# A change to a kernel

A Trainium2 kernel in Tile. Each change is traced through the code before it is run; then its result is given, and at the end why.

## The inputs

The reference program's inputs, by name, type and shape:

~~~text
x: float32 [384, 1024]
src: int32 [6528]
dst: int32 [6528]
edge_type_5: int32 [6528]
L0_gnn_edge_type_weights: float32 [4]
L0_gnn_wq: float32 [1024, 1024]
L0_gnn_bq: float32 [1024]
L0_gnn_wk: float32 [1024, 1024]
L0_gnn_bk: float32 [1024]
L0_gnn_wv: float32 [1024, 1024]
L0_gnn_bv: float32 [1024]
L0_gnn_wiq: float32 [1024, 1024]
L0_gnn_biq: float32 [1024]
L0_gnn_wik: float32 [1024, 1024]
L0_gnn_bik: float32 [1024]
L0_gnn_wiv: float32 [1024, 1024]
L0_gnn_biv: float32 [1024]
L0_gnn_wo: float32 [1024, 1024]
L0_gnn_bo: float32 [1024]
~~~

## The kernel

This version passes the check below. Lines that stand in the diff are not repeated here, as marked.

~~~python
from contextlib import ExitStack
import concourse.bass as bass
import concourse.tile as tile
from concourse import mybir
from concourse.masks import make_identity
from concourse._compat import with_exitstack
F32 = mybir.dt.float32
F32R = mybir.dt.float32r
I32 = mybir.dt.int32
F16 = mybir.dt.float16
PSC = 32768.0
BF16 = mybir.dt.bfloat16
AF = mybir.ActivationFunctionType
OP = mybir.AluOpType
AX = mybir.AxisListType
N, D, NT, KT, NP = 384, 1024, 3, 8, 8
E = 6528
EC = E // 128
CELLS = N * N
EPS = 1e-5
@with_exitstack
def gnn_kernel(ctx: ExitStack, tc: tile.TileContext, x, edges, erows, etw, wq, wk, wv, wiq, wik, wiv, wo,
               bcol, bo, out):
    nc = tc.nc
    const = ctx.enter_context(tc.tile_pool(name="const", bufs=1))
    big = ctx.enter_context(tc.tile_pool(name="big", bufs=1))
    wpool = ctx.enter_context(tc.tile_pool(name="wpool", bufs=4))
    work = ctx.enter_context(tc.tile_pool(name="work", bufs=2))
    psum = ctx.enter_context(tc.tile_pool(name="psum", bufs=2, space=bass.MemoryType.PSUM))
    dram = ctx.enter_context(tc.tile_pool(name="dram", bufs=1, space=bass.MemoryType.DRAM))
    ctx.enter_context(tc.manual_schedule())
    EB = 6
    NTAB, RNG = 3, EC // 3
    JI = [0, 1, 3, 5, 8, 11, 14, RNG]
# ... lines 35 to 41 stand in the diff
    chunks += [("iv", k) for k in range(8)] + [("k", m) for m in range(8)]
    for p in range(8):
        chunks += [("iq", p), ("ik", p)]
    chunks += [("o", k) for k in range(8)]
    W = {"v": wv, "q": wq, "k": wk, "iq": wiq, "ik": wik, "iv": wiv, "o": wo}
    raw, whl = {}, {}
    NCH = len(chunks)
    def load(w):
        if w >= NCH:
            return
        n, m = chunks[w]
        raw[w] = wpool.tile([128, D], F32, tag="raw", name="raw", bufs=4)
        nc.sync.dma_start(raw[w], W[n][m])
    def weight_scale(w):
        return {"iv": u_iv, "iq": u_iq, "o": u_o}.get(chunks[w][0])
    def split_hi(w, dst=None, dve=False):
        if w >= NCH:
            return
        if dst is None:
            t = wpool.tile([128, 2, D], F32R, tag="whl", name="whl", bufs=4)
            dst = t.rearrange("p a n -> p (a n)")
        sc = weight_scale(w)
        if sc is not None:
            dst = dst.bitcast(F16)
        whl[w] = dst[:, 0:D], dst[:, D:2 * D]
        hi = whl[w][0]
        if sc is not None:
            if dve:
                nc.vector.tensor_scalar(hi, raw[w], sc, None, op0=OP.mult)
            else:
                nc.scalar.activation(hi, raw[w], AF.Copy, scale=sc)
        elif dve:
            nc.vector.tensor_copy(hi, raw[w])
        else:
            nc.scalar.activation(hi, raw[w], AF.Copy)
    def split_lo(w, eng=None):
        if w < NCH:
            hi, lo = whl[w]
            sc = weight_scale(w)
            if sc is not None:
                nc.vector.scalar_tensor_tensor(lo, raw[w], sc, hi, op0=OP.mult, op1=OP.subtract)
# ... lines 83 to 118 stand in the diff
    G3 = gtile("g3")
    xall = G3.bitcast(F32).rearrange("p a k n -> p (a k n)")
    xt = [xall[:, t * D:(t + 1) * D] for t in range(NT)]
    xn = [xall[:, (NT + t) * D:(NT + t + 1) * D] for t in range(NT)]
    ert = work.tile([128, N], F32, tag="e", name="er", bufs=EB)
    er = ert[:, :2 * EC].bitcast(I32)
    for t in range(NT):
        nc.sync.dma_start(xt[t], x[t * 128:(t + 1) * 128, :])
    nc.sync.dma_start(er, erows)
    load(0)
    ed = const.tile([128, 3 * EC], I32, name="ed")
    nc.sync.dma_start(ed, edges)
    load(1)
    bc = const.tile([128, 48], F32, name="bc")
    nc.sync.dma_start(bc, bcol)
    ew = const.tile([128, 4], F32, name="ew")
    nc.sync.dma_start(ew, etw.partition_broadcast(128))
# ... lines 136 to 147 stand in the diff
    edge = const.tile([128, 4, EC], F32, name="edge")
    key, cnt, val = (edge[:, c, :] for c in range(3))
    idx = edge[:, 3, :].bitcast(I32)
    tmpe = ed.bitcast(F32).rearrange("p (a c) -> p a c", a=3)
    tabs = [dram.tile([CELLS + 128, 1], F32, name=f"tab{g}") for g in range(NTAB)]
    ma = const.tile([128, NT, N], F32, name="ma")
    krow = dram.tile([EC, 128], F32, name="krow")
    zero = work.tile([128, N], F32, tag="e", name="zero", bufs=EB)
    mbt = {}
    def mask_consts():
        nc.gpsimd.memset(upper, 1.0)
        nc.gpsimd.affine_select(upper, upper, pattern=[[1, 128]], compare_op=OP.is_gt, fill=0.0, base=0,
                                channel_multiplier=-1)
        nc.gpsimd.iota(dump.bitcast(I32), pattern=[[0, 1]], base=CELLS, channel_multiplier=1)
        nc.gpsimd.tensor_copy(w8[:, 8:9], dump.bitcast(I32))
        nc.gpsimd.memset(zero, 0.0)
    def mask_fill():
        nc.gpsimd.memset(ma, -3.0e38)
        for j in range(NT):
            nc.gpsimd.tensor_scalar(ma[:, j, j * 128:(j + 1) * 128], ident, 3.0e38, -3.0e38, op0=OP.mult, op1=OP.add)
    def table_clear(g):
        nc.sync.dma_start(tabs[g][:CELLS, :].rearrange("(j p m) o -> p j (m o)", p=128, m=N),
                          zero[:, None, :].to_broadcast([128, NT, N]))
    def mask_floats():
        nc.gpsimd.tensor_copy(ed.bitcast(F32), ed)
    def mask_keys():
        nc.gpsimd.tensor_scalar(tmpe[:, 0, :], tmpe[:, 0, :], float(N), None, op0=OP.mult)
        nc.gpsimd.tensor_tensor(key, tmpe[:, 0, :], tmpe[:, 1, :], OP.add)
    def softplus_a():
        nc.vector.tensor_scalar(w8[:, 0:4], ew, 0.0, None, op0=OP.max)
        nc.vector.scalar_tensor_tensor(w8[:, 4:8], ew, -1.0, ew, op0=OP.mult, op1=OP.min)
    def softplus_b():
        nc.scalar.activation(w8[:, 4:8], w8[:, 4:8], AF.Exp)
        nc.scalar.activation(w8[:, 4:8], w8[:, 4:8], AF.Ln, bias=1.0)
        nc.scalar.activation(sq, epsc, AF.Exp)
    def softplus_c():
        nc.vector.tensor_tensor(w8[:, 4:8], w8[:, 4:8], w8[:, 0:4], OP.add)
        nc.vector.tensor_scalar(w8[:, 4:8], w8[:, 4:8], 8.0, 1.0e-37, op0=OP.mult, op1=OP.max)
    def mask_values():
        t, ty = tmpe[:, 0, :], tmpe[:, 2, :]
        nc.gpsimd.tensor_scalar(val, ty, 0.0, w8[:, 7:8], op0=OP.is_equal, op1=OP.mult)
        for i in range(4):
            nc.gpsimd.tensor_scalar(t, ty, float(i + 1), w8[:, 4 + i:5 + i], op0=OP.is_equal, op1=OP.mult)
            nc.gpsimd.tensor_tensor(val, val, t, OP.add)
    krt = work.tile([128, N], F32, tag="e", name="kr", bufs=EB)
    kf = ert[:, :2 * EC]
    def key_rows():
        nc.gpsimd.tensor_copy(kf, er)
        nc.gpsimd.tensor_scalar(kf[:, :EC], kf[:, :EC], float(N), None, op0=OP.mult)
        nc.gpsimd.tensor_tensor(krt[:, :EC], kf[:, :EC], kf[:, EC:], OP.add)
        nc.sync.dma_start(krow.rearrange("c j -> (c j)").rearrange("(p e) -> p e", p=128), krt[:, :EC])
    rows = {}
    PA = 6
    sc_order = [r * RNG + j for j in range(RNG) for r in range(NTAB)]
    def parts(g):
        return [(r * RNG + g * PA, min(r * RNG + (g + 1) * PA, (r + 1) * RNG)) for r in range(NTAB)]
    krv = {}
    def key_load(g, s):
        if s == 0:
            t = work.tile([128, 2, NT, N], F32, tag="pt", name="rows")
            krv[g] = t.rearrange("p a k n -> p (a k n)")
        c0, c1 = parts(g)[s]
        dst = krv[g][:, s * PA * 128:(s * PA + c1 - c0) * 128]
        for c in range(c0, c1):
            rows[c] = krv[g][:, (s * PA + c - c0) * 128:(s * PA + c - c0 + 1) * 128]
        nc.sync.dma_start(dst, krow[c0:c1, :].rearrange("c j -> (c j)").partition_broadcast(128))
    def mask_base():
        for j in range(NT):
            d = work.tile([128, N], F32, tag="e", name="d", bufs=EB)
            nc.gpsimd.tensor_tensor(d[:, :128], ident, w8[:, 7:8].to_broadcast([128, 128]), OP.mult)
            blk = ma[:, j, j * 128:(j + 1) * 128]
            nc.gpsimd.tensor_tensor(blk, blk, d[:, :128], OP.add)
    def mask_detect(c):
        junk = work.tile([128, 128], mybir.dt.bfloat16, tag="junk", name="junk", bufs=2)
        nc.vector.scalar_tensor_tensor(junk, rows[c], key[:, c:c + 1], upper,
                                       op0=OP.is_equal, op1=OP.mult, accum_out=cnt[:, c:c + 1])
    def mask_index(j0, j1):
        k, n, i, t0 = (a.rearrange("p (r j) -> p r j", r=NTAB)[:, :, j0:j1] for a in (key, cnt, idx, tmpe[:, 0, :]))
        nc.vector.scalar_tensor_tensor(t0, n, 2.0 * CELLS, k, op0=OP.mult, op1=OP.add)
        nc.vector.tensor_scalar(i, t0, w8[:, 8:9], None, op0=OP.min)
    def mask_scatter(i):
        c = sc_order[i]
        nc.gpsimd.indirect_dma_start(out=tabs[c // RNG],
                                     out_offset=bass.IndirectOffsetOnAxis(ap=idx[:, c:c + 1], axis=0),
                                     in_=val[:, c:c + 1], in_offset=None)
    def mask_load(g):
        assert nsc[0] == EC
        if g % 2 == 0:
            mbt["t"] = work.tile([128, 2, NT, N], F32, tag="pt", name="mbs")
        mbt[g] = mbt["t"][:, g % 2, :, :]
        nc.gpsimd.dma_start(mbt[g], tabs[g][:CELLS, :].rearrange("(j p m) o -> p j (m o)", p=128, m=N))
    def mask_select(g):
        nc.vector.copy_predicated(ma, mbt[g].bitcast(I32), mbt[g])
    hT = gtile("g1")
# ... lines 242 to 248 stand in the diff
        nc.vector.bn_aggr(lnt[:, 2 * t:2 * t + 2],
                          lnt[:, 30 + 12 * t:42 + 12 * t].rearrange("p (a b) -> p a b", a=2))
        if t < 2:
            nc.scalar.mul(negm[:, t:t + 1], lnt[:, 2 * t:2 * t + 1], -1.0)
    def ln_root():
        nc.scalar.activation(root, var, AF.Sqrt, bias=epsc, scale=0.25)
        nc.scalar.activation(vq, var, AF.Identity, bias=epsc, scale=0.25)
    def ln_rstd():
        nc.vector.reciprocal(inv, root)
        nc.vector.tensor_tensor(inv, inv, vq, OP.mult)
        nc.vector.tensor_tensor(root, root, inv, OP.add)
        nc.vector.reciprocal(rstd, root)
    def ln_row():
        ps = bank("t")
        for t in range(NT):
            nc.tensor.transpose(ps[:, t * 128:(t + 1) * 128], rstd[:, t:t + 1].to_broadcast([128, 128]), ident)
        nc.scalar.activation(rrow, ps[:, :N], AF.Copy)
    def ln_sub(t, c0, c1, eng):
        src, dst = xt[t][:, c0:c1], xn[t][:, c0:c1]
        if eng is nc.scalar:
            nc.scalar.activation(dst, src, AF.Identity, bias=negm[:, t:t + 1])
        elif eng is nc.gpsimd:
            nc.gpsimd.tensor_tensor(dst, src, lnt[:, 2 * t:2 * t + 1].to_broadcast([128, c1 - c0]), OP.subtract)
        else:
            nc.vector.tensor_scalar(dst, src, lnt[:, 2 * t:2 * t + 1], None, op0=OP.subtract)
# ... lines 274 to 280 stand in the diff
            pss.append(ps)
        return pss
    def ln_hi(t, half, ps, eng=None):
        hi = hT[:, 0, half * 4:half * 4 + 4, t * 128:(t + 1) * 128]
        if eng is None:
            nc.scalar.activation(hi, ps.rearrange("p (k n) -> p k n", k=4), AF.Relu)
        else:
            eng.tensor_scalar(hi, ps.rearrange("p (k n) -> p k n", k=4), 0.0, None, op0=OP.max)
    def ln_lo(t, half, ps):
        hi = hT[:, 0, half * 4:half * 4 + 4, t * 128:(t + 1) * 128]
        lo = hT[:, 1, half * 4:half * 4 + 4, t * 128:(t + 1) * 128]
        nc.vector.scalar_tensor_tensor(lo, ps.rearrange("p (k n) -> p k n", k=4), 0.0, hi.bitcast(F32),
                                       op0=OP.max, op1=OP.subtract)
    def warm(n):
        for i in range(n):
            ps = bank("g")
            nc.tensor.transpose(ps[:, :128], ident, ident)
    mask_consts()
    warm(WARM[0])
    ln_bn(0, 0)
    ln_bn(0, 1)
    ln_mean(0)
    ln_sub(0, 0, 512, nc.scalar)
    ln_sub(0, 512, D, nc.gpsimd)
    p0 = ln_transpose(0)
    warm(WARM[1])
    ln_bn(1, 0)
    ln_bn(1, 1)
    ln_mean(1)
    ln_sub(1, 0, 512, nc.scalar)
    ln_sub(1, 512, D, nc.gpsimd)
    ln_hi(0, 0, p0[0])
    ln_hi(0, 1, p0[1])
    key_rows()
    load(2)
    load(3)
    for s in range(NTAB):
        key_load(0, s)
    ln_bn(2, 0)
    ln_bn(2, 1)
    ln_mean(2)
    ln_sub(2, 0, 512, nc.vector)
    ln_sub(2, 512, D, nc.vector)
    p1 = ln_transpose(1)
    warm(WARM[2])
    ln_hi(1, 0, p1[0])
    ln_hi(1, 1, p1[1])
    p2 = ln_transpose(2)
    t0 = wpool.tile([128, 2, D], F32R, tag="whl", name="whl", bufs=4)
    whl[0] = (t0[:, 0, :], t0[:, 1, :])
    nc.vector.tensor_copy(t0[:, 0, 0:512], raw[0][:, 0:512])
    nc.scalar.activation(t0[:, 0, 512:D], raw[0][:, 512:D], AF.Copy)
    for c in (slice(0, 512), slice(512, D)):
        nc.gpsimd.tensor_tensor(t0[:, 1, c], raw[0][:, c], t0[:, 0, c].bitcast(F32), OP.subtract)
    load(4)
    ln_hi(2, 0, p2[0], nc.vector)
    ln_hi(2, 1, p2[1])
    ln_root()
    ln_lo(0, 0, p0[0])
    ln_lo(1, 0, p1[0])
    ln_lo(2, 0, p2[0])
    ln_lo(0, 1, p0[1])
    ln_lo(1, 1, p1[1])
    ln_lo(2, 1, p2[1])
    ln_rstd()
    softplus_a()
    mask_floats()
    split(1, nc.gpsimd)
    split_hi(2)
    softplus_b()
    mask_keys()
    def mm3(ps, lhi, llo, rhi, rlo, first, last):
        nc.tensor.matmul(ps, lhi, rhi, start=first, stop=False)
        nc.tensor.matmul(ps, lhi, rlo, start=False, stop=False)
        nc.tensor.matmul(ps, llo, rhi, start=False, stop=last)
    def colmm(ps, w, src, k):
# ... lines 357 to 375 stand in the diff
            post.append(lambda: nc.vector.scalar_tensor_tensor(dst[:, 1, k, :], src[:, k, :], u, dst[:, 0, k, :],
                                                               op0=OP.mult, op1=OP.subtract))
    w = 0
    pend, post = [], []
    def flush(last=False):
        while pend:
            pend.pop(0)()
        while last and post:
            post.pop(0)()
    def slot_head(w):
        if w > 0:
            split_hi(w + 2)
        planes_of(w - 9, vT, vF, u_v)
        if w > 16:
            planes_of(w - 17, qT, qF, u_q)
        if w != 1:
            flush()
        scan_sum(w)
        bound_max(w)
        split_lo(w + 2)
        while post:
            post.pop(0)()
# ... lines 398 to 409 stand in the diff
            slot_head(w)
            ps = bank("g")
            if w == 0:
                al = (0, N)
                for a, b, ks, (n0, n1) in ((0, 0, range(KT), (0, 256)), (0, 0, range(KT), (256, N)),
                                           (1, 0, range(4), al), (0, 1, range(4), al), (1, 0, range(4, KT), al),
                                           (0, 1, range(4, KT), al)):
                    for k in ks:
                        nc.tensor.matmul(ps[:, n0:n1], whl[0][a][:, k * 128:(k + 1) * 128], src[:, b, k, n0:n1],
                                         start=(a == b == k == n0 == 0), stop=(b == 1 and k == KT - 1))
            else:
                for k in range(KT):
                    colmm(ps, w, src, k)
                    if w == 1 and k == 3:
                        ln_row()
                        flush()
                    if k == 6:
                        bounds(w)
                    if w == 26 and k == 3:
                        v2_scale()
# ... lines 430 to 436 stand in the diff
            w += 1
    def extra_v(m):
        detect(m)
    def detect(s):
        if s == 0:
            softplus_c()
            mask_values()
        if s < NTAB:
            table_clear(s)
        if 3 <= s < 6:
            key_load(1, s - 3)
        if 9 <= s < 12:
            key_load(2, s - 9)
        detects(DETECTS[s])
        if s >= 3:
            scatters(2)
        residual(s - 8)
    res = big.tile([128, NT, D], F32, tag="g5", name="res")
    xb = [res[:, t, :] for t in range(NT)]
    bob = {}
    def residual(k):
        if k == 0:
            t = work.tile([128, 2, 2, N], F32R, tag="ks", name="bot")
            bob["b"] = t.bitcast(F32).rearrange("p a k n -> p (a k n)")[:, 0:D]
            nc.sync.dma_start(bob["b"], bo.partition_broadcast(128))
        if 1 <= k < 4:
            nc.sync.dma_start(xb[k - 1], x[(k - 1) * 128:k * 128, :])
    def residual_add(i):
        y = res[:, i // 2, i % 2 * 512:i % 2 * 512 + 512]
        nc.gpsimd.tensor_tensor(y, y, bob["b"][:, i % 2 * 512:i % 2 * 512 + 512], OP.add)
    nde = [0]
    def detects(n):
        for i in range(nde[0], min(EC, nde[0] + n)):
            mask_detect(sc_order[i])
            if i + 1 == NTAB * JI[1]:
                mask_index(JI.pop(0), JI[0])
            nde[0] = i + 1
    def extra_q(m):
        if m == 5:
            mask_fill()
        detect(8 + m)
    nsc = [0]
    def scatters(n):
        for _ in range(n):
            if nsc[0] < EC:
                mask_scatter(nsc[0])
                nsc[0] += 1
    def staged(tag):
        g = gtile(tag).rearrange("p a k n -> p (a k n)")
# ... lines 486 to 497 stand in the diff
        for t in range(NT):
            for h in range(2):
                mm3(accs[t * 2 + h], vT[:, 0, k, t * 128:(t + 1) * 128], vT[:, 1, k, t * 128:(t + 1) * 128],
                    hi[:, h * 512:(h + 1) * 512], lo[:, h * 512:(h + 1) * 512], k == 0, k == KT - 1)
        bounds(w)
        detects(2)
        scatters(2)
        if k == 0:
            mask_base()
# ... lines 507 to 514 stand in the diff
        nc.vector.tensor_reduce(vmax[:, i:i + 1], accs[i], axis=AX.X, op=OP.max, apply_absolute_value=True)
    def v2_top():
        nc.vector.tensor_tensor(u_sum, u_v, u_iv, OP.mult)
        nc.vector.tensor_tensor(t_sum, t_v, t_iv, OP.mult)
        nc.vector.tensor_scalar(bias_ao, bc[:, 40:48], u_sum, None, op0=OP.mult)
        nc.vector.tensor_reduce(vmax[:, 6:7], bias_ao, axis=AX.X, op=OP.max, apply_absolute_value=True)
        nc.vector.tensor_reduce(t_v2, vmax[:, 0:7], axis=AX.X, op=OP.max)
    def v2_scale():
        ps = bank("g")
        nc.tensor.transpose(ps[:, :128], t_v2.to_broadcast([128, 128]), ident)
        power(t_v2, u_v2, ps[:, :128])
        nc.vector.tensor_scalar(bias_ao, bias_ao, u_v2, 0.5, op0=OP.mult, op1=OP.mult)
        nc.vector.scalar_tensor_tensor(t_out, t_v2, 2.0, t_sum, op0=OP.mult, op1=OP.mult)
# ... lines 528 to 536 stand in the diff
        a = accs[i].rearrange("p (a b) -> p a b", a=8)
        nc.scalar.activation(hi, a, AF.Copy, scale=u_v2)
        post.append(lambda: nc.vector.scalar_tensor_tensor(lo, a, u_v2, hi, op0=OP.mult, op1=OP.subtract))
    def extra_k(m):
        nonlocal vhl
        if m == 1:
            vhl = big.tile([128, NT, 2 * NP, 2, 64], F16, tag="g4", name="vhl")
        if m == 0:
            pend.extend((lambda i=i: v2_max(i)) for i in (3, 4))
            pend.append(v2_top)
        if m >= 2:
            pend.append(lambda: v2_evac((5, 0, 1, 2, 3, 4)[m - 2]))
        scatters(2)
        if m >= 5:
            mask_load(m - 5)
        if m >= 2:
            residual_add(m - 2)
    v2_early()
    for i in (5, 0, 1, 2):
        v2_max(i)
    kT = gtile("g2")
    proj(hT, kT, 1, extra_k)
# ... lines 559 to 591 stand in the diff
        later.clear()
        for f in todo:
            f()
    def run_tasks():
        while tasks:
            tasks.pop(0)()
    def qk_head(w):
        if pendq:
            pendq.pop(0)()
# ... lines 601 to 608 stand in the diff
        elif eng is None and now[0] >= 0:
            later.append(lambda: split_lo(w + 2))
# ... lines 611 to 624 stand in the diff
            for n in ("iq", "ik"):
                tasks.append(lambda w=w: qk_head(w))
                if now[0] < 0:
                    run_tasks()
                gps[w] = bank("g")
# ... lines 630 to 635 stand in the diff
        tasks.append(lambda: pendq.pop(0)())
# ... lines 637 to 644 stand in the diff
    oacc = {}
    KH = 4
    def wo_prep(k):
        dst = None
        if k == 4:
            otile[0] = gtile("g3").rearrange("p a k n -> p (a k n)")
        if 4 <= k < 7:
            g, b = otile[0], (k - 4) * 2048
            dst = g[:, b:b + 2048]
        split_hi(WO + k, dst, k in ODVE)
        later.append(lambda: later.append(lambda: split_lo(WO + k)))
        load(WO + k + 3)
    def omm(t, h, k, c=(0, 512)):
        hi, lo = (a[:, h * 512 + c[0]:h * 512 + c[1]] for a in whl[WO + k])
        mm3(oacc[t, h][:, c[0]:c[1]], ao[:, 0, k, t * 128:(t + 1) * 128], ao[:, 1, k, t * 128:(t + 1) * 128],
            hi, lo, k in (0, KH), k in (KH - 1, KT - 1))
    OT = [(0, 0), (0, 1), (1, 0), (1, 1), (2, 0), (2, 1)]
    OREADY = 18
    now = [-1]
    wready = [0, 0] + [99] * 6
    def ysum(a, c=(0, 512)):
        t, h = OT[a]
        y = xb[t][:, h * 512 + c[0]:h * 512 + c[1]]
        nc.vector.scalar_tensor_tensor(y, oacc[t, h][:, c[0]:c[1]], t_out, y, op0=OP.mult, op1=OP.add)
        return y
    ysums = []
    def flush_y(n=6):
        for _ in range(min(n, len(ysums))):
            ysum(ysums.pop(0))
    def fill_o():
        first = [(a, k) for c in (0, 2) for a in range(3) for k in (c, c + 1)]
        first += [(a, k) for a in range(3, 6) for k in range(KH)]
        for a, k in first:
            while now[0] < wready[k] or now[0] < 6 * k + OREADY:
                yield 0
            if k == 0:
                oacc[OT[a]] = bank("g")
            omm(*OT[a], k)
            if k == KH - 1:
                ysums.append(a)
            yield 4
        bank_step = (0, 0, 0, 49, 50)
        todo = [(a, k) for k in range(KH, 7) for a in (0, 1, 3, 4, 2)]
        while todo:
            ready = [q for q in todo if now[0] >= max(6 * q[1] + OREADY, wready[q[1]], bank_step[q[0]])]
            if not ready:
                yield 0
                continue
            a, k = ready[0]
            todo.remove(ready[0])
            if k == KH:
                oacc[OT[a]] = bank("gggss"[a])
            omm(*OT[a], k)
# ... lines 698 to 765 stand in the diff
        nc.gpsimd.tensor_tensor(ao[:, 1, p, :], aof[p], ao[:, 0, p, :], OP.subtract)
    gens = [fill_qk(), fill_o()]
    credit = [0.0]
    def fill(n):
        credit[0] += n
        while credit[0] > 0 and gens:
            try:
                c = next(gens[0])
            except StopIteration:
                gens.pop(0)
                continue
            if c == 0:
                credit[0] = 0.0
                return
            credit[0] -= c
# ... lines 781 to 822 stand in the diff
            wready[wp] = i + 3
            wp += 1
        flush_y()
    while gens:
        now[0] = 999
        fill(999)
    flush_y()
    def finish(a, c=(0, 512)):
        t, h = OT[a]
        y = ysum(a, c)
        nc.sync.dma_start(out[t * 128:(t + 1) * 128, h * 512 + c[0]:h * 512 + c[1]], y)
    for a in range(5):
# ... lines 835 to 841 stand in the diff
def kernel(x, src, dst, edge_type_5, L0_gnn_edge_type_weights, L0_gnn_wq, L0_gnn_bq, L0_gnn_wk, L0_gnn_bk,
           L0_gnn_wv, L0_gnn_bv, L0_gnn_wiq, L0_gnn_biq, L0_gnn_wik, L0_gnn_bik, L0_gnn_wiv, L0_gnn_biv,
           L0_gnn_wo, L0_gnn_bo):
    import numpy as np
    import concourse.bacc as bacc
    from concourse.bass_utils import run_bass_kernel_spmd
    def rows(w):
        return np.ascontiguousarray(np.asarray(w).reshape(8, 128, 8, 128).transpose(0, 3, 2, 1)).reshape(8, 128, 1024)
    def cols(w):
        return np.ascontiguousarray(np.asarray(w).T).reshape(8, 128, 1024)
    ins = {
        "x": np.asarray(x),
        "edges": np.ascontiguousarray(np.concatenate(
            [np.asarray(a).reshape(EC, 128).T for a in (src, dst, edge_type_5)], axis=1)),
        "erows": np.ascontiguousarray(np.concatenate([np.asarray(a).reshape(128, EC) for a in (src, dst)], axis=1)),
        "etw": np.asarray(L0_gnn_edge_type_weights),
        "wq": rows(L0_gnn_wq), "wk": rows(L0_gnn_wk), "wv": rows(L0_gnn_wv),
        "wiq": rows(L0_gnn_wiq), "wik": rows(L0_gnn_wik),
        "wiv": cols(L0_gnn_wiv), "wo": cols(L0_gnn_wo),
        "bcol": np.ascontiguousarray(np.concatenate(
            [np.asarray(b).reshape(8, 128).T for b in (L0_gnn_bq, L0_gnn_bk, L0_gnn_bv, L0_gnn_biq, L0_gnn_bik, L0_gnn_biv)],
            axis=1)),
        "bo": np.asarray(L0_gnn_bo),
    }
    nc = bacc.Bacc("TRN2", target_bir_lowering=False, num_devices=1)
    arrays, args = {}, []
    for name, a in ins.items():
        arrays[f"in_{name}_dram"] = a
        args.append(nc.dram_tensor(f"in_{name}_dram", a.shape, mybir.dt.from_np(a.dtype), kind="ExternalInput").ap())
    args.append(nc.dram_tensor("out_0_dram", (N, D), F32, kind="ExternalOutput").ap())
    with tile.TileContext(nc) as tc:
        gnn_kernel(tc, *args)
    r = run_bass_kernel_spmd(nc, [arrays], core_ids=[0])
    return r.results[0]["out_0_dram"]
~~~

## The check

Each version is built for the chip and then run in the instruction-level simulator with its race detector on. The run must end, and the outputs must be finite and agree with the reference within bounds. A version can fail by a data race, a semaphore race, a deadlock, NaN or inf, wrong values, a read of memory that it has not written, or a refusal by the build. The simulator fills memory that was never written with NaN and refuses most reads of bytes that still belong to an earlier tile. Tile gives a tile its slot at its first write; tiles of one tag take their slots in the order in which the code first writes them, while other ready work may be reordered; a deadlock over slots is found when the kernel is built.

## Change 1, to the kernel above

~~~diff
--- before.py
+++ after.py
@@ -35,7 +35,7 @@
     WARM = (24,2,0)
     DETECTS = (0, 3, 6, 2, 2, 2, 4, 4, 4, 2, 2, 2, 2, 2, 2, 2)
     def bank(tag):
-        return psum.tile([128, 512], F32, tag=tag, name=tag, bufs={"g": 3, "a": 1}.get(tag, 2))
+        return psum.tile([128, 512], F32, tag=tag, name=tag, bufs={"g": 3, "s": 3}.get(tag, 1))
     def gtile(tag):
         return big.tile([128, 2, KT, N], F32R, tag=tag, name=tag)
     chunks = [("v", m) for m in range(8)] + [("q", m) for m in range(8)]
@@ -83,36 +83,59 @@
             else:
                 (eng or nc.vector).tensor_tensor(lo, raw[w], hi.bitcast(F32), OP.subtract)
     scan = big.tile([128, 3, D], F32, tag="g4", name="scan")
-    SCANS = [("iv", i + 3, i + 5) for i in range(8)] + [("iq", i + 13, i + 15) for i in range(8)]
-    SCANS += [("o", i + 25, i + 27) for i in range(8)]
+    SCANS = [("iv", i + 3, 1) for i in range(8)] + [("iq", i + 13, 1) for i in range(8)]
+    SCANS += [("ik", at, 2) for at in (21, 22, 25, 26, 27, 28, 29, 30)] + [("o", i + 31, 1) for i in range(8)]
     def scan_buf(i):
-        return scan[:, i % 3, :] if i < 16 else qF3[:, i % 3, :]
+        return scan[:, i % 3, :] if i < 16 else qF3[:, (i - 16) % 3, :]
     def scan_load(w):
         for i, (n, at, _) in enumerate(SCANS):
             if at == w:
                 nc.sync.dma_start(scan_buf(i), W[n][i % 8])
     def scan_sum(w):
-        for i, (n, _, at) in enumerate(SCANS):
-            if at == w:
+        for i, (n, at, r) in enumerate(SCANS):
+            if at + 2 == w:
                 x = scan_buf(i)
-                nc.scalar.activation(x, x, AF.Abs, accum_out=l1[:, 1 + i // 16, i % 8:i % 8 + 1])
+                nc.scalar.activation(x, x, AF.Square if n in ("iq", "ik") else AF.Abs,
+                                     accum_out=l1[:, r, i % 8:i % 8 + 1])
+    def exponent(t):
+        nc.vector.tensor_scalar(t.bitcast(I32), t.bitcast(I32), 0x7F800000, None, op0=OP.bitwise_and)
     def power(t, u, src):
         nc.vector.tensor_reduce(t, src, axis=AX.X, op=OP.max)
-        nc.vector.tensor_scalar(t.bitcast(I32), t.bitcast(I32), 0x7F800000, None, op0=OP.bitwise_and)
+        exponent(t)
         nc.vector.tensor_scalar(t, t, 2.0 ** -40, 2.0 ** -14, op0=OP.max, op1=OP.mult)
         nc.vector.reciprocal(u, t)
-    BOUNDS = {8: 0, 13: 1, 16: 2, 23: 3, 37: 4}
+    def root_power(t, u, src):
+        nc.vector.tensor_reduce(t, src, axis=AX.X, op=OP.add)
+        nc.vector.tensor_scalar(t.bitcast(I32), t.bitcast(I32), 1, 0x7F800000, op0=OP.logical_shift_right,
+                                op1=OP.bitwise_and)
+        nc.vector.tensor_scalar(t, t, 2.0 ** -104, 2.0 ** 50, op0=OP.max, op1=OP.mult)
+        nc.vector.reciprocal(u, t)
     def bound_of(w):
-        return ((0, t_v, u_v), (1, t_iv, u_iv), (0, t_q, u_q), (1, t_iq, u_iq), (2, t_o, u_o))[BOUNDS[w]]
+        return {8: (0, t_v, u_v, 0), 13: (1, t_iv, u_iv, 0), 16: (0, t_q, u_q, 1), 23: (1, t_iq, u_iq, 1),
+                32: (0, t_k, u_k, 1), 33: (2, t_ik, u_ik, 1), 42: (1, t_o, u_o, 0)}.get(w)
     def bound_max(w):
-        if w in BOUNDS:
-            i, t, _ = bound_of(w)
-            nc.vector.tensor_reduce(t, l1[:, i, :], axis=AX.X, op=OP.max)
+        if bound_of(w):
+            i, t, _, sq = bound_of(w)
+            nc.vector.tensor_reduce(t, l1[:, i, :], axis=AX.X, op=OP.add if sq else OP.max)
     def bound(w):
-        _, t, u = bound_of(w)
+        _, t, u, sq = bound_of(w)
         ps = bank("g")
         nc.tensor.transpose(ps[:, :128], t.to_broadcast([128, 128]), ident)
-        power(t, u, ps[:, :128])
+        (root_power if sq else power)(t, u, ps[:, :128])
+    def bias_max():
+        nc.vector.tensor_reduce(bmax, bc[:, 24:40].rearrange("p (a b) -> p a b", a=2), axis=AX.X, op=OP.max,
+                                apply_absolute_value=True)
+        ps = bank("g")
+        for i in range(2):
+            nc.tensor.transpose(ps[:, i * 128:i * 128 + 128], bmax[:, i:i + 1].to_broadcast([128, 128]), ident)
+        nc.vector.tensor_reduce(bmax, ps[:, 0:256].rearrange("p (a b) -> p a b", a=2), axis=AX.X, op=OP.max)
+    def score_scale(i, t, u, ta, tb, bias):
+        nc.vector.scalar_tensor_tensor(t, ta, 2.0 ** 29, tb, op0=OP.mult, op1=OP.mult)
+        nc.vector.tensor_tensor(t, t, bmax[:, i:i + 1], OP.add)
+        exponent(t)
+        nc.vector.tensor_scalar(t, t, 2.0 ** -14, 2.0 ** -50, op0=OP.mult, op1=OP.max)
+        nc.vector.reciprocal(u, t)
+        nc.vector.tensor_scalar(bias, bc[:, 24 + 8 * i:32 + 8 * i], u, None, op0=OP.mult)
     def split(w, lo_eng=None, dst=None, hi_dve=False):
         split_hi(w, dst, hi_dve)
         split_lo(w, lo_eng)
@@ -136,12 +159,13 @@
     ident = const.tile([128, 128], F32, name="ident")
     make_identity(nc, ident)
     upper = const.tile([128, 128], F32, name="upper")
-    small = const.tile([128, 57], F32, name="small")
+    small = const.tile([128, 76], F32, name="small")
     epsc, sq, dump = (small[:, c:c + 1] for c in range(3))
     w8, vmax = small[:, 4:16], small[:, 16:24]
     t_v, u_v, t_iv, u_iv, t_v2, u_v2, t_o, u_o, t_sum, u_sum, t_out = (small[:, c:c + 1] for c in range(24, 35))
-    bias_ao, bias_q = small[:, 40:48], small[:, 48:56]
-    t_q, u_q, t_iq, u_iq, u_c, neg_c = (small[:, c:c + 1] for c in (35, 36, 37, 38, 39, 56))
+    bias_ao, bias_q, bias_k, bmax = small[:, 40:48], small[:, 48:56], small[:, 56:64], small[:, 64:66]
+    t_q, u_q, t_iq, u_iq, u_c = (small[:, c:c + 1] for c in range(35, 40))
+    neg_c, t_k, u_k, t_ik, u_ik, t_q2, u_q2, t_k2, u_k2, sc_q = (small[:, c:c + 1] for c in range(66, 76))
     l1 = const.tile([128, 3, 8], F32, name="l1")
     nc.vector.memset(epsc, EPS / 4)
     nc.scalar.activation(sq, epsc, AF.Sqrt)
@@ -242,7 +266,7 @@
     lnt = work.tile([128, N], F32, tag="e", name="lnt", bufs=EB)
     var, negm, root, vq, inv, rstd = (lnt[:, c:c + NT] for c in (4, 8, 12, 16, 20, 24))
     var = lnt[:, 1:2 * NT:2]
-    rrow = work.tile([128, 2, N], F32R, tag="qs", name="rrow").bitcast(F32)[:, 0, :]
+    rrow = work.tile([128, N], F32, tag="qp", name="rrow")
     def ln_bn(t, h):
         nc.vector.bn_stats(lnt[:, 30 + 12 * t + 6 * h:36 + 12 * t + 6 * h], xt[t][:, h * 512:(h + 1) * 512])
     def ln_mean(t):
@@ -274,7 +298,7 @@
     def ln_transpose(t):
         pss = []
         for half in range(2):
-            ps = bank("st"[half] if t < 2 else "ga"[half])
+            ps = bank(("ss", "st", "ga")[t][half])
             for j in range(4):
                 k = half * 4 + j
                 nc.tensor.transpose(ps[:, j * 128:(j + 1) * 128], xn[t][:, k * 128:(k + 1) * 128], ident)
@@ -357,19 +381,17 @@
         hi, lo = whl[w]
         mm3(ps[:, :N], hi[:, k * 128:(k + 1) * 128], lo[:, k * 128:(k + 1) * 128],
             src[:, 0, k, :], src[:, 1, k, :], k == 0, k == KT - 1)
-    def evac(ps, hi, lo, bias):
-        nc.scalar.activation(hi, ps[:, :N], AF.Identity, bias=bias)
-        nc.vector.scalar_tensor_tensor(lo, ps[:, :N], bias, hi.bitcast(F32), op0=OP.add, op1=OP.subtract)
-    def evac_row(ps, hi, lo, bias):
+    def evac_row(ps, m, hi, lo, bias):
         f = work.tile([128, N], F32, tag="e", name="f", bufs=EB)
         nc.vector.tensor_tensor(f, ps[:, :N], rrow, OP.mult)
         nc.scalar.activation(hi, f, AF.Identity, bias=bias)
+        nc.scalar.activation(lo, hi.bitcast(F32), AF.Square, accum_out=l1[:, 0, m:m + 1])
         post.append(lambda: nc.vector.scalar_tensor_tensor(lo, f, bias, hi.bitcast(F32), op0=OP.add, op1=OP.subtract))
     def evac_f(ps, dst, m, bias):
         f = work.tile([128, N], F32, tag="e", name="f", bufs=EB)
         nc.vector.tensor_tensor(f, ps[:, :N], rrow, OP.mult)
         nc.scalar.activation(dst[:, m, :], f, AF.Identity, bias=bias)
-        nc.scalar.activation(f, dst[:, m, :], AF.Abs, accum_out=l1[:, 0, m:m + 1])
+        nc.scalar.activation(f, dst[:, m, :], AF.Square if dst is qF else AF.Abs, accum_out=l1[:, 0, m:m + 1])
     def planes_of(k, dst, src, u):
         if 0 <= k < KT:
             nc.scalar.activation(dst[:, 0, k, :], src[:, k, :], AF.Copy, scale=u)
@@ -398,12 +420,19 @@
         load(w + 5)
         scan_load(w)
     def bounds(w):
-        if w in BOUNDS:
+        if bound_of(w):
             bound(w)
+        if w == 10:
+            bias_max()
         if w == 23:
-            nc.vector.tensor_tensor(u_c, u_q, u_iq, OP.mult)
-            nc.vector.tensor_scalar(bias_q, bc[:, 24:32], u_c, None, op0=OP.mult)
-            nc.vector.scalar_tensor_tensor(neg_c, t_q, -0.125, t_iq, op0=OP.mult, op1=OP.mult)
+            score_scale(0, t_q2, u_q2, t_q, t_iq, bias_q)
+            nc.vector.scalar_tensor_tensor(sc_q, t_q, t_iq, u_q2, op0=OP.mult, op1=OP.mult)
+        if w == 33:
+            score_scale(1, t_k2, u_k2, t_k, t_ik, bias_k)
+            nc.vector.tensor_tensor(u_c, u_q2, u_k2, OP.mult)
+            nc.vector.scalar_tensor_tensor(neg_c, t_q2, -0.125, t_k2, op0=OP.mult, op1=OP.mult)
+        if w == 42:
+            nc.vector.tensor_tensor(t_out, t_out, t_o, OP.mult)
     def proj(src, dst, bidx, extra=None):
         nonlocal w
         for m in range(8):
@@ -430,7 +459,7 @@
             if bidx != 1:
                 pend.append(lambda ps=ps, m=m: evac_f(ps, dst, m, bc[:, bidx * 8 + m:bidx * 8 + m + 1]))
             else:
-                pend.append(lambda ps=ps, m=m: evac_row(ps, dst[:, 0, m, :], dst[:, 1, m, :],
+                pend.append(lambda ps=ps, m=m: evac_row(ps, m, dst[:, 0, m, :], dst[:, 1, m, :],
                                                         bc[:, bidx * 8 + m:bidx * 8 + m + 1]))
             if extra:
                 extra(m)
@@ -486,12 +515,13 @@
         f = g.bitcast(F32)[:, 0:KT * N]
         return f, f.rearrange("p (k n) -> p k n", k=KT), \
             g.bitcast(F16)[:, 2 * KT * N:].rearrange("p (a k n) -> p a k n", a=2, k=KT)
+    qF = None
     _, vF, vT = staged("g2")
     proj(hT, vF, 2, extra_v)
     f, qF, qT = staged("g3")
     qF3 = f.rearrange("p (c n) -> p c n", c=3)
     proj(hT, qF, 0, extra_q)
-    accs = [bank("ststag"[i]) for i in range(6)]
+    accs = [bank("ssstag"[i]) for i in range(6)]
     for k in range(8):
         slot_head(w)
         hi, lo = whl[w]
@@ -507,8 +537,7 @@
         w += 1
     vhl = None
     def v2_early():
-        t = work.tile([128, 2, N], F32R, tag="nat", name="tv", bufs=2)
-        tv = t.bitcast(F32).rearrange("p a n -> p (a n)")[:, :512]
+        tv = work.tile([128, 512], F32, tag="aof", name="tv")
         nc.scalar.activation(tv, accs[5], AF.Copy)
         accs[5] = tv
     def v2_max(i):
@@ -528,9 +557,6 @@
     def mask_scale():
         for j in range(NT):
             nc.vector.tensor_scalar(ma[:, j, :], ma[:, j, :], u_c, -3.0e38, op0=OP.mult, op1=OP.max)
-    def o_scale():
-        bound(W0 + 5)
-        nc.vector.tensor_tensor(t_out, t_out, t_o, OP.mult)
     def v2_evac(i):
         t, h = divmod(i, 2)
         hi, lo = (vhl[:, t, h * 8:h * 8 + 8, s, :] for s in range(2))
@@ -559,33 +585,16 @@
     flush(True)
     ao = gtile("g1").bitcast(F16).rearrange("p a k n -> p (a k n)")[:, :2 * KT * N]
     ao = ao.rearrange("p (a k n) -> p a k n", a=2, k=KT)
-    issues = []
-    stacks = {}
+    qk = {}
     gps = {}
     def qk_done(w):
         n, p = chunks[w]
-        q2 = nc.scalar if p == 0 else nc.sync
-        nat = work.tile([128, 2, N], F32R, tag="nat", name="nat", bufs=2)
-        evac(gps[w], nat[:, 0, :], nat[:, 1, :], bias_q[:, p:p + 1] if n == "iq" else bc[:, 32 + p:33 + p])
-        nf = nat.bitcast(F32)
-        if n == "iq":
-            qs = work.tile([128, 2, N], F32R, tag="qs", name="qs")
-            qf = qs.bitcast(F32)
-            copies = [(nc.sync, qf[0:64, 0, :], nf[0:64, 0, :]), (q2, qf[64:128, 0, :], nf[0:64, 1, :]),
-                      (nc.sync, qf[0:64, 1, :], nf[64:128, 1, :]), (q2, qf[64:128, 1, :], nf[64:128, 0, :])]
-            stacks["q", p] = qs
-        else:
-            ks = work.tile([128, 2, 2, N], F32R, tag="ks", name="ks")
-            kf = ks.bitcast(F32)
-            copies = [(q2 if r else nc.sync, kf[r * 64:(r + 1) * 64, o, :, :], nf[o * 64:(o + 1) * 64, :, :])
-                      for o in range(2) for r in range(2)]
-            stacks["k", p] = ks
-        for q, a, b in copies:
-            issue = lambda q=q, a=a, b=b: q.dma_start(a, b)
-            if q is nc.scalar:
-                issues.append(issue)
-            else:
-                issue()
+        f = work.tile([128, 512], F32, tag="aof", name="f")[:, :N]
+        pl = qk[n, p] = work.tile([128, 2, N], F16, tag="qp" if n == "iq" else "kp", name=n)
+        sc, b = (sc_q, bias_q) if n == "iq" else (u_k2, bias_k)
+        nc.scalar.activation(f, gps[w][:, :N], AF.Identity, scale=sc, bias=b[:, p:p + 1])
+        nc.vector.tensor_copy(pl[:, 0, :], f)
+        nc.gpsimd.tensor_tensor(pl[:, 1, :], f, pl[:, 0, :], OP.subtract)
     tasks, later = [], []
     def run_later():
         todo = later[:]
@@ -601,8 +610,6 @@
         if 0 < w - W0 < NTAB:
             mask_select(w - W0)
         split_hi(w + 2)
-        while issues:
-            issues.pop(0)()
         eng = nc.gpsimd if (w + 2) % 2 == PAR else None
         if w + 2 >= WO:
             later.append(lambda: later.append(lambda: split_lo(w + 2)))
@@ -611,14 +618,13 @@
         else:
             split_lo(w + 2, eng)
         load(w + 5)
+        scan_load(w)
         scan_sum(w)
         if w == W0:
             mask_select(0)
         if w == W0 + NTAB - 1:
             mask_scale()
         bound_max(w)
-        if w == W0 + 6:
-            o_scale()
     def fill_qk():
         nonlocal w
         for p in range(8):
@@ -630,6 +636,8 @@
                 src = qT if n == "iq" else kT
                 for k in range(KT):
                     colmm(gps[w], w, src, k)
+                    if k == 5:
+                        bounds(w)
                     yield 3
                 pendq.append(lambda w=w: qk_done(w))
                 w += 1
@@ -637,8 +645,8 @@
     pendq = []
     W0 = 32
     WO = NCH - 8
-    DT = (0,)
-    PRE, RATE, RATE_O, RATE_E = 84, 7.9, 8, 8
+    DT = (0, 1)
+    PRE, STEP, UNIT = 72, 2.03, 0.1675
     WSTEPS = (35, 37, 41, 44, 47, 51)
     PAR, ODVE = 1, ()
     otile = {}
@@ -698,68 +706,73 @@
             yield 4
     st_ps, es, sts, tps, avs, aof = {}, {}, {}, {}, {}, {}
     S = 48
+    def tile_of(i):
+        p, r = divmod(i, 6)
+        t, o = divmod(r, 2)
+        return p, t, o
+    TERMS = ((0, 0), (1, 0), (0, 1))
     def do_S(i):
-        h, t = divmod(i, 3)
-        p, o = divmod(h, 2)
-        qs, ks = stacks["q", p], stacks["k", p]
-        ps = st_ps[i] = bank("s")
-        for s in range(2):
-            nc.tensor.matmul(ps[:, :N], qs[:, o, t * 128:(t + 1) * 128], ks[:, o, s, :], start=(s == 0), stop=(s == 1))
+        p, t, _ = tile_of(i)
+        q, k = qk["iq", p], qk["ik", p]
+        pair = [bank("s") for _ in range(2)]
+        for j, (a, b) in enumerate(TERMS):
+            for o in range(2):
+                r = slice(o * 64, o * 64 + 64)
+                nc.tensor.matmul(pair[o][:, :N], q[r, a, t * 128:(t + 1) * 128], k[r, b, :], start=(j == 0), stop=(j == 2))
+        st_ps[i], st_ps[i + 1] = pair
     def do_ttr(i):
-        t = i % 3
+        t = tile_of(i)[1]
         e = es[i] = work.tile([128, N], F32, tag="e", name="e", bufs=EB)
         s = sts[i] = work.tile([128, 4], F32, tag="s", name="s", bufs=10)
         nc.vector.tensor_tensor_reduce(e, st_ps.pop(i)[:, :N], ma[:, t, :], neg_c, 3.0e38, OP.add, OP.min, s[:, 0:1])
     def do_exp(i):
         s = sts[i]
         nc.scalar.activation(es[i], es[i], AF.Exp, bias=s[:, 0:1], scale=-1.0, accum_out=s[:, 1:2])
-    ptv, plv = [], []
+    ptv = []
     def pt_setup():
         for _ in range(2):
             f = work.tile([128, 2, NT, N], F32, tag="pt", name="pt").rearrange("p a k n -> p (a k n)").bitcast(F16)
             ptv.extend(f[:, j * 6 * N:(j + 1) * 6 * N].rearrange("p (c n) -> p c n", c=6) for j in range(2))
-        f = ptv.pop()
-        plv.extend(f[:, 2 * j:2 * j + 2, :] for j in range(3))
     def do_norm(i):
         s = sts[i]
         nc.vector.reciprocal(s[:, 2:3], s[:, 1:2])
-        if i % 3 in DT:
+        if tile_of(i)[1] in DT:
             nc.vector.tensor_scalar(s[:, 2:3], s[:, 2:3], PSC, None, op0=OP.mult)
         else:
             nc.gpsimd.tensor_tensor(es[i], es[i], s[:, 2:3].to_broadcast([128, N]), OP.mult)
     planes = {}
     def do_high(i):
-        planes[i] = plv[i // 3 % 3]
+        planes[i] = work.tile([128, 2, N], F16, tag="pl", name="pl", bufs=4)
         nc.scalar.activation(planes[i][:, 0, :], es[i], AF.Copy, scale=sts[i][:, 2:3])
     def do_low(i):
         pl = planes[i]
         nc.vector.scalar_tensor_tensor(pl[:, 1, :], es.pop(i), sts[i][:, 2:3], pl[:, 0, :], op0=OP.mult, op1=OP.subtract)
+    def pt_of(i):
+        p, t, o = tile_of(i)
+        return ptv[(2 * p + o) % 4], slice(t * 128, t * 128 + 128)
     def do_turn(i):
-        h, t = divmod(i, 3)
-        nc.sync.dma_start_transpose(ptv[h % 3][:, :, t * 128:(t + 1) * 128],
-                                    planes.pop(i).rearrange("p a n -> p (a n)"))
+        pt, c = pt_of(i)
+        nc.sync.dma_start_transpose(pt[:, :, c], planes.pop(i).rearrange("p a n -> p (a n)"))
     def turn_mm(i):
         ps = tps[i] = bank("t")
         for k in range(3):
             nc.tensor.transpose(ps[:, k * 128:(k + 1) * 128], es[i][:, k * 128:(k + 1) * 128], ident)
     def do_pt(i):
-        h, t = divmod(i, 3)
-        pt = ptv[h % 3]
-        hi, lo = (pt[:, s * 3:s * 3 + 3, t * 128:(t + 1) * 128] for s in range(2))
+        pt, c = pt_of(i)
+        hi, lo = (pt[:, s * 3:s * 3 + 3, c] for s in range(2))
         pv = tps.pop(i)[:, :N].rearrange("p (k n) -> p k n", k=3)
         nc.scalar.activation(hi, pv, AF.Copy, scale=PSC)
         later.append(lambda: nc.vector.scalar_tensor_tensor(lo, pv, PSC, hi, op0=OP.mult, op1=OP.subtract))
-    TERMS = ((0, 0), (1, 0), (0, 1))
     def av_mm(p):
         ps = avs[p] = bank("a")
         for k in range(3):
             for j, (sv, sp) in enumerate(TERMS):
                 for o in range(2):
                     h = 2 * p + o
-                    nc.tensor.matmul(ps[o * 64:o * 64 + 64, :N], vhl[:, k, h, sv, :], ptv[h % 3][:, 3 * sp + k, :],
+                    nc.tensor.matmul(ps[o * 64:o * 64 + 64, :N], vhl[:, k, h, sv, :], ptv[h % 4][:, 3 * sp + k, :],
                                      start=(k == 0 and j == 0), stop=(k == 2 and j == 2))
     def do_ao(p):
-        f = aof[p] = work.tile([128, N], F32, tag="aof", name="aof")
+        f = aof[p] = work.tile([128, 512], F32, tag="aof", name="aof")[:, :N]
         nc.scalar.activation(f, avs.pop(p)[:, :N], AF.Identity, scale=0.5 / PSC, bias=bias_ao[:, p:p + 1])
     def do_aos(p):
         nc.scalar.activation(ao[:, 0, p, :], aof[p], AF.Copy)
@@ -781,42 +794,39 @@
     fill(PRE)
     pt_setup()
     wp = 2
-    t_at, a_at = {}, {}
-    for h in range(16):
-        for t in (1, 2):
-            t_at.setdefault(3 * h + 7 if h < 15 else 3 * h + 5 + t, []).append(3 * h + t)
-        if h % 2:
-            a_at[3 * h + 10 if h < 15 else 3 * h + 9] = h // 2
+    t_at = {i + (5 if i < S - 2 else 4): i for i in range(S) if tile_of(i)[1] not in DT}
+    a_at = {6 * p + 13 if p < 7 else 54: p for p in range(8)}
     for i in range(S + 12):
         now[0] = i
-        r = RATE if len(gens) == 2 else RATE_O if i < S else RATE_E
+        scores = i < S and i % 2 == 0
+        r = (STEP - 0.62 * scores - 0.33 * (i in t_at) - 1.6 * (i in a_at)) / UNIT
         fill(r / 2)
-        if i < S:
+        if scores:
             do_S(i)
         fill(r / 2)
         if 0 <= i - 1 < S:
             do_ttr(i - 1)
         run_later()
-        if 0 <= i - 4 < S and (i - 4) % 3 in DT:
+        if 0 <= i - 4 < S and tile_of(i - 4)[1] in DT:
             do_low(i - 4)
         if 0 <= i - 2 < S:
             do_exp(i - 2)
         if 0 <= i - 3 < S:
             do_norm(i - 3)
-            if (i - 3) % 3 in DT:
+            if tile_of(i - 3)[1] in DT:
                 do_high(i - 3)
-        for x in t_at.get(i, []):
-            turn_mm(x)
+        if i in t_at:
+            turn_mm(t_at[i])
         if i in a_at:
             av_mm(a_at[i])
-        for x in t_at.get(i - 1, []):
-            do_pt(x)
+        if i - 1 in t_at:
+            do_pt(t_at[i - 1])
         if i - 1 in a_at:
             do_ao(a_at[i - 1])
         if i - 2 in a_at:
             do_aos(a_at[i - 2])
         run_tasks()
-        if 0 <= i - 4 < S and (i - 4) % 3 in DT:
+        if 0 <= i - 4 < S and tile_of(i - 4)[1] in DT:
             do_turn(i - 4)
         if i in WSTEPS:
             wo_prep(wp)
@@ -835,7 +845,7 @@
         omm(*OT[a], 7)
         finish(a)
     for c in ((0, 256), (256, 512)):
-        oacc[OT[5]] = bank("t")
+        oacc[OT[5]] = bank("t" if c[0] else "a")
         for k in range(KH, 8):
             omm(*OT[5], k, c)
         finish(5, c)
~~~

### Trace

1. The hunks in diff order.
 - `bank`: tags g 3, s 3, others 1 (t, a), so 8 banks. Before: g 3, a 1, s 2, t 2, also 8.
 - `SCANS`, `scan_buf`, `scan_sum`: third field becomes the l1 row; "ik" scans join; buffers qF3 `(i-16)%3`.
 - `root_power`, `bound_of`, `bias_max`, `score_scale`: new scalars.
 - `small` grows to 76 columns. `rrow` moves to tag "qp" as F32 [128,384].
 - `ln_transpose` bank tags; `evac_row` squares into `lo`; `evac_f` squares for qF.
 - `bounds`; accs tags "ssstag"; `tv` moves to tag "aof".
 - `qk_done` writes F16 planes in tags "qp" and "kp"; the stacks and their DMAs go.
 - `do_S` becomes row-tiled matmuls on partitions 0-63 and 64-127, into two "s" banks.
 - pt buffers: 4 in ptv; planes move to tag "pl" with 4 bufs. Schedule tables change. The last output uses banks a, then t.

2. LN banks: t=0 takes s,s; t=1 takes s,t; t=2 takes g,a. Six live tiles: s three, t one, g one, a one. `warm` uses g with 3 bufs. `ln_lo` reads p0, p1 and p2 at the end. After `p2[0]` takes a g bank, no other g use is made before its reads end in printed code except the projection's `bank("g")`, later in code. `ln_row` takes bank "t", whose previous tile p1[1] is released after `ln_lo(1,1)`, earlier in code. Closed.

3. accs: "ssstag" gives s,s,s,t,a,g. Does anything else hold t? `ln_row` ended at w==1. `bounds(w)` within that loop uses a g bank: g is 3, one held. Loop w = 24..31, and `bound_of` holds 8,13,16,23,32,33,42, so nothing there. `accs[5]` goes to `tv`, tag "aof", with the default bufs of work, 2. In `extra_k`, `v2_evac` is deferred for m>=2 in order 5,0,1,2,3,4. w indices: v 0-7, iv 8-15? The first projection is v (0-7), q is 8-15, iv is chunks 16-23, k is 24-31, iq/ik from 32. So the accs loop is w=16..23, and `bounds(16)` and `bounds(23)` occur in it. `bound(16)` takes one g; accs[5] holds one g; the projection's last g banks are still pending evac. Three g suffice once flush runs in `slot_head(16)`.

4. Order of t at w==23: `bounds(23)` runs `bound`, then `score_scale(0,...)`, with t_q from w 16 and bmax from w 10. `proj` calls `bounds(w)` at k==6; for w=10 `bias_max` allocates a second g beside ps of w=10, and w=9 has been flushed at head. Two or three g: fits. bmax [128,2] reduces bc 24:40 viewed (2,8), giving [128,2]. The transposes write two 128-column ranges of one bank; transposes overwrite their own bytes and the second clears only bits. Closed.

5. l1 rows and timing. Row 0: v uses w=0..7, evac'd by 8, and `bound_max(8)` follows `flush` in slot_head. q: m=0..7 at w 8..15 is evac'd at heads 9..16. Head 8 evacuates v's m=7, then reduces row 0. `bound_max(16)` reads q. k: w 24..31, evac at heads 25..32; `flush(True)` after proj takes the last, and `bound_max(32)` is in qk_head(32). Row 1: iv sums at w=i+5, 5..12, and bound 13. iq at 15..22, bound 23. "o" at 33..40, bound 42. Row 2: ik at 23,24,27..32, bound 33. No overlap: iv ends at 12 and iq begins at 15.

6. `qF3` buffers. Scan i=16 loads at w=21, when qF (tag g3, f the first KT*N F32 = 3072 = 3x1024) must be dead. `planes_of(w-17)` for w>16 copies qF planes k=0..7 at w 17..24. Is qF3 overwritten early? i=16 loads at w=21 into columns 0:1024 of f. In floats, qF[:,m,:] spans m*384, so 0:1024 covers m=0,1 and 2 up to 1152 (1024 inside m=2). By slot_head(21) `planes_of(4)` has been issued; scan_load follows it. m 0..2 done, their lo plane in post drained in the same head before scan_load. i=17 at w=22: columns 1024:2048, m=2..5 (5 spans 1920..2304). `planes_of(5)` runs at w=22 in the same head before scan_load. Closed. i=18 at w=25: 2048:3072, m=5..7; planes_of(7) at w=24. Closed. The gap between 22 and 25 fits this.

7. Buffer reuse: i=19 at w=26 uses buffer 0, i=16 summed at 23. i=20 (27) uses buffer 1, i=17 summed 24. i=21 (28) buffer 2, i=18 summed 27. i=22 (29), i=19 summed 28. i=23 (30) buffer 1, i=20 summed 29. i=24 (31) buffer 2, i=21 summed 30. i=25 (32) buffer 0, i=22 summed 31. Then 33.. likewise, i=31 at 38, summed 40. qk_head calls scan_load before scan_sum, and the sum one slot earlier is ahead of that. `wo_prep(4)` takes a new "g3" tile, which needs qF3 and qT free: with PRE=72, wp 4 comes at step 41. The qk fill has 16 slots, w to 47; qT is read by iq up to w=46. Is fill_qk finished when `gtile("g3")`'s first write (split_hi at step 41) is issued? This is a question of program order with `manual_schedule`.

8. Rates: r=(2.03-0.62s-0.33t-1.6a)/0.1675. Total qk cost is 16*8*3=384. PRE=72 gives 24 matmul groups, 3 slots. The remaining 312. Per 6-step period: 12.18-1.86-0.66-1.6=8.06, /0.1675=48.1 units, less t/a early. So 312/48.1 is 6.5 periods, about 39 steps, fewer with early a absent: a_at starts at 13, saving 2*1.6/0.1675=19 units over the first two periods plus. So about step 36-37. Step 41 is after. The scores need order too: pair p (step 6p) needs qk of w=33+2p done. At step 6p, units are 72+~48p(+19). Slot end for pair p is 48(p+1)=48p+48, and qk_done for ik runs through tasks one slot later: `pendq` pops at the next qk_head, run by run_tasks at a step end, or in the gen when now<0. Pair 0: PRE=72 reaches 24 groups, mid w=34; head 34 pops qk_done(33). Good. Pair 1 at step 6: 72+ about 68 =140, needs w=36 head at 96 units plus. Comfortable.

9. Slots "qp"/"kp": bufs 2. rrow occupies "qp", last read by evac_row for k's final slot, flushed before. The lead: at step 6p, the fill is at 72+48p+24; qk_done for pair p+2 needs 48(p+2)+24..=48p+120 units, executed when w reaches 36+2p or so, whose plane slot belongs to pair p, last read in do_S(6p+4). The units at step 6p+4 are 72+48p+~19+~32=48p+123. iq of pair p+2 is w=36+2p, complete at 48p+96+24=48p+120, its qk_done appended at the next head into tasks and run at step end after do_S. A write placed before the old tile's last reader in a strict engine order would deadlock. For p=0 by step: scores steps r=8.42, odd steps 12.12; t_at is i+5 for i%6 in 4,5: steps 9,10,15,16,... So steps 0..4: 72+8.4+12.1+8.4+12.1+4.2=117 before do_S(4). 120 is not reached before do_S(4), and qk_done would run in run_tasks after it. Closed for p=0. For p=1, reader step 10: sum of steps 0..9 is 5*(8.42+12.12)=102.7-1.97=100.7, +half step 10 (6.45/2=3.2) +72=176 against 168: w=38 finished by about step 9 or 10. Its qk_done is popped by the qk_head(39) task, run in run_tasks at a step end. Head 39 is appended at unit 168, where cumulative before step 9 is 72+82.2=154; step 9 adds 10.2 giving 164.4; step 10's first half 167.6, under 168 but credit is consumed while positive, so the generator overshoots and may pass it.

10. Test of that overshoot: at step 10 the first half leaves the generator just at 168 or 171, appending head 39 to tasks. But tasks run only at the end of step 10, after do_S(10) which reads the pair 1 slot. Closed. For p=2, reader step 16: per-step a at 13 costs 9.6. Cumulative before step 16: 8*20.54=164.3, minus t at 9,10,15 =5.9, minus a 9.6, =148.8, +72=220.8 against 216. Step 15 adds 10.2 from 210.7, so 216 is passed in step 15; head 41 runs at the end of step 15. It pops qk_done(40), iq of pair 4, which takes the slot of pair 2, whose last reader is do_S(16).

11. Correcting the pair: w=40 is pair (40-32)/2=4, whose slot belonged to pair 2; pair 2's scores are i=12,14,16. The 216 mark counts fully issued slots: w=40 finishes at 9*24=216. Likewise w=38 is pair 3, slot of pair 1, finish 7*24=168, reader step 10: consistent with step 9. So at the end of step 15, `pl` of iq 4 is written by vector and gpsimd, waiting on do_S(16)'s matmuls. Does the PE reach do_S(16) without that write? Between them PE runs fill, which needs a `gps` g bank released by qk_done(38)'s ACT read, and that precedes the wait in vector. do_S(16) needs s banks freed: 3 banks, each do_S takes 2; the banks of i=12,13,14,15 are freed by do_ttr(i) on vector at step i+1. do_S(16) needs two banks: tiles alternate, the pair at 16 reuses slots of tiles 13 and 14, needing ttr(13) and ttr(14), in steps 14 and 15, both before run_tasks of step 15. So PE can run do_S(16), provided its first half fill does not wait on the vector write. Fill half is w=41 matmuls: `whl[41]`, split by split_hi/lo at head 39, earlier. g banks: gps[41] allocated. No cycle. Tile allocates slots in code order at first write; tile release of the old needs its later reader, a read later in program order than the new write. Under `manual_schedule`, instructions keep the order written, so a slot requested while its old tile still has a later reader cannot be granted: the release for the old tile comes after its last accessor in order.

12. That depends on exact credit. Exact credit to the end of step 15: rates 12.119 plain odd, 8.418 plain even, t subtracts 1.970, a 9.552 (step 13: 2.567). Steps 0..15: 8*20.537=164.30-5.91-9.55=148.84. Issued at PRE: 72, credit 0, so 24 yields; the generator then overshoots up to 3: after 24th yield credit is 0 and stops. By the end of 15 yields = ceil(148.84/3)=50, total 74 of 72 needed (9 slots x8). The 72nd+1 yield, 73, requires the head of w=41. So head 41 is appended by step 15, which was reached when 48 yields were consumed: credit needed >144; before the second half of 15, 143.8; so in 15's second half. run_tasks at the end of step 15 runs `qk_head(41)` and pops pendq: pendq then holds qk_done(40), appended after its 8th yield. So it does run before do_S(16).

13. Does work keep a strict order of slots? The planner of manual schedule is not printed; semaphore waits alone would let vector wait for PE's later matmul, as step 11 shows without a cycle, because engines are separate. Vector's blocked copy is followed by do_ttr(15) at step 16, needed later by do_S(18). PE's do_S(16) has no dependence on it. But the tile's release is emitted after all accessors, and a builder taking instructions in written order meets the new first write before do_S(16). That order leaves the slot never free: a deadlock over slots at build, if order is strict globally; if ordered per engine, PE advances. The task says other ready work may be reordered, which favours the latter.

14. Remaining places. Pair members' quadrants: do_S row tiles at 0 and 64 write different banks, as the PSUM page of the Trainium skill asks of different row tiles. "aof" has 2 bufs shared by f in qk_done and do_ao: do_aos and the gpsimd subtract follow two steps after; f may be issued between in order, and between do_ao (i+1) and do_aos (i+2) only one run_tasks lies, normally one slot. Closed. ptv[h%4]: av at 6p+13 reads before pair p+2's do_turn at 6p+12+4=6p+16. Closed. pl with 4 bufs: high at i+3, turn at i+4. Closed. Final tile: banks t and a, each free after av. score magnitudes: 2^29*t_a*t_b with t at norm/2^14 scales gives bound*2; the F16 planes stay in range by Cauchy-Schwarz. In root_power, shifting the float's bits right by one halves the biased exponent: 127+e becomes about 63+e/2, and 2^50 scale restores 2^(-64+50)=2^-14. Mixed shift and and are both bit operations. Closed.

15. Weighing: arithmetic, banks and buffers hold. The riskiest access is the iq plane slot of pair 4 taken before do_S(16); per-engine order (step 11) lets PE free it. A pass is the likelier forecast, with a slot deadlock as the main alternative.

Verdict before the run: it passes the check (chance of passing: 62 in 100).

### Result

The version passed the check.

## Why change 1 passed

A near version deadlocked:

~~~text
DeadlockException: Deadlock detected!
Tile iq_2164 (needed by I-2166, InstTensorCopy from kernel.py::596) is waiting for a slot of tag 'qp' of pool 'work' (bufs=2); all of that tag's slots are held by iq_1905, iq_2019.
Tile s_2199 (needed by I-2201, InstMatmult from kernel.py::721) is waiting for a slot of tag 's' (without tag= or offset=, a tile's tag is its name) of pool 'psum' (bufs=3); all of that tag's slots are held by s_2143, s_2144, s_2198.
If the tiles on a line above must be live at the same time, raise bufs= for their tag or give some of them another tag.
  line 882, in kernel: with tile.TileContext(nc) as tc:
~~~

From that version to this one:

~~~diff
--- before.py
+++ after.py
@@ -647,5 +647,5 @@
     WO = NCH - 8
     DT = (0, 1)
-    PRE, STEP, UNIT = 84, 2.03, 0.1675
+    PRE, STEP, UNIT = 72, 2.03, 0.1675
     WSTEPS = (35, 37, 41, 44, 47, 51)
     PAR, ODVE = 1, ()
~~~

The narrowest place is the "qp" slot (default `bufs=2`), which the iq planes of pair p+2 take over from pair p. In `qk_done`, the first write is `nc.vector.tensor_copy(pl[:, 0, :], f)`. Pair p's last reader is `do_S(6p+4)`. If the copy is queued first, Vector waits for that read, and every later `do_ttr` on Vector waits behind the copy. `do_S(6p+4)` takes two of three "s" banks while the previous pair may still hold two, so it needs `do_ttr(6p+2)`, which step 6p+3 issues before `run_tasks()`.

The copy is therefore safe from the end of step 6p+3 on. `PRE` = 72 gives that: pair 3's copy needs 168 - 72 = 96 units, and the fills total 90.6 after step 8 and 100.7 after step 9. For pair 4, 144 falls in step 15 (138.7, then 148.8). Later periods repeat this.

With `PRE` = 84 pair 2's copy needs 36 units and falls in step 3, which is still safe, but pair 3's threshold is 84, passed in step 8. The copy then stands before `do_ttr(8)`. The message fits: the TensorCopy wants "qp", and a Matmult wants a fourth "s" tile while `s_2143`, `s_2144` (likely scores 8 and 9) and `s_2198` hold all three. The rule, that under `manual_schedule` a blocked first write holds up its engine's later work, comes from the message and code.

On a chip. No chip run of this version is shown, and a pass in the simulator leaves that open.

The trace in hindsight. Step 11 decided it: `do_ttr(14)` precedes the copy, so PE can run `do_S(16)`.

Step 9 is false at "cumulative before step 9 is 72+82.2=154", and step 10 builds on it: that sum stops after step 7. The value is 162.6, then 172.7 after step 9, so pair 3's copy runs at the end of step 9, before `do_S(10)`, not after it. It has the same form as pair 4's case and closes by the same bank argument.

Step 8 says "mid w=34"; 24 groups complete all eight of w=34. Step 9 puts the fill at 72+48p+24 at step 6p; for p=0 it is 72, and for p=1 it is 133.6 rather than 144.

Step 3 first says "w = 24..31" and "nothing there"; it corrects itself to 16..23, with bounds at 16 and 23.

Step 13 rested on a guess about the builder. The pass settles it: a slot's new first write may stand before the old tile's last reader when engines can still advance. The last sentences of step 11, that such a slot cannot be granted, are therefore false, and so is step 9 where it says that such an order would deadlock.

To carry over. When a fill rate or prologue constant moves a tile's first write ahead of the old tile's last reader, list what that engine has queued behind the write and check whether the reader needs any of it, here a `do_ttr` that frees an "s" bank.
